# A change to a kernel

A Trainium2 kernel in raw Bass. Each change is traced through the code before it is run; then its result is given, and at the end why.

## The inputs

The reference program's inputs, by name, type and shape:

~~~text
x: float32 [8, 64, 512]
ctx_4096: float32 [8, 1601, 512]
L0_xattn_Wq_d: float32 [512, 64]
L0_xattn_W_qk: float32 [64, 512]
L0_xattn_Wkv_d: float32 [512, 32]
L0_xattn_Wv_u: float32 [32, 512]
L0_attn_freqs_cos: float32 [1, 64]
L0_attn_freqs_sin: float32 [1, 64]
L0_attn_wq: float32 [4096, 512]
L0_attn_wk: float32 [1024, 512]
L0_attn_wv: float32 [1024, 512]
L0_attn_wo: float32 [512, 4096]
L0_attn_k_cache: float32 [128, 32, 8, 128]
L0_attn_v_cache: float32 [128, 32, 8, 128]
L0_attn_block_idx: int32 [16]
L0_ffn_w1: float32 [1792, 512]
L0_ffn_mean_w1: float32 [1792, 512]
L0_ffn_w2: float32 [512, 1792]
L0_ffn_mean_w2: float32 [512, 1792]
L0_ffn_w3: float32 [1792, 512]
L0_ffn_mean_w3: float32 [1792, 512]
~~~

## The kernel

This version passes the check below. Parts that the changes do not touch are left out, as marked.

~~~python
from contextlib import ExitStack
import concourse.bass as bass
from concourse import mybir
F32 = mybir.dt.float32
F32R = mybir.dt.float32r
I32 = mybir.dt.int32
ALU = mybir.AluOpType
ACT = mybir.ActivationFunctionType
AX = mybir.AxisListType
P = 128
BANK = 512
BATCH, SEQ, DIM = 8, 64, 512
TOK = BATCH * SEQ
TT = TOK // P
DC = DIM // P
# ... lines 16 to 31 left out
NH, NKV, HD = 32, 8, 128
REP = NH // NKV
BLOCK, NBLK, TOPK = 32, 128, 16
NSEL = TOPK * BLOCK
ST = NSEL // P
KEYS = NSEL + SEQ
HALF = KEYS // 2
GSCALE = float(HD) ** -0.5
INTER = 1792
CH = INTER // P
# ... lines 42 to 45 left out
def wait(eng, sem, count):
    if isinstance(count, int) and count <= 0:
        return
    eng.wait_ge(sem, count)
def stand_alone(eng, core):
    eng.wait_ge(core.first_stage, 1)
class Core:
    def __init__(self, nc, ctx, arg, out):
        self.nc, self.ctx, self.arg, self.out = nc, ctx, arg, out
        self.psum = ctx.enter_context(nc.psum_tensor("psum", [P, 8, BANK], F32))
# ... lines 56 to 62 stand in the diff
        self.ctx_in = [self.sem(f"ctx_in{i}") for i in range(2)]
        self.first_stage = self.sem("first_stage_reached")
    def sb(self, name, shape, dt=F32, ctx=None):
        return (ctx or self.ctx).enter_context(self.nc.sbuf_tensor(name, shape, dt))
    def sem(self, name, ctx=None):
        return (ctx or self.ctx).enter_context(self.nc.semaphore(name))
class LayerNorm:
    def __init__(self, core, name, ctx, parts=None, exact=None, exact_tokens=0, first_bank=0):
        self.core, self.parts, self.exact, self.exact_tokens, self.first_bank = core, parts, exact, exact_tokens, first_bank
# ... lines 72 to 81 left out
        self.s_tr = core.sem(f"{name}_transposed", ctx)
        self.s_high = core.sem(f"{name}_high_done", ctx)
        self.s_low = core.sem(f"{name}_low_done", ctx)
        self.s_exact = core.sem(f"{name}_exact_done", ctx)
    def turned(self, j):
        return self.core.psum[:, self.first_bank + j, :].rearrange("p (c t) -> p c t", c=DC)
    def normalise(self, dve):
# ... lines 89 to 94 left out
        dve.tensor_scalar(self.rstd[:, :], self.mean_var[:, :, 1], EPS, None, ALU.add).then_inc(self.s_var, 1)
# ... lines 96 to 101 left out
    def root(self, act):
        act.wait_ge(self.s_var, 1)
        act.activation(self.rstd[:, :], self.rstd[:, :], ACT.Sqrt).then_inc(self.s_root, 1)
# ... lines 105 to 111 left out
    def copy_out(self, act):
        for j in range(TT):
            act.wait_ge(self.s_tr, j + 1)
            n = min(P, self.exact_tokens - j * P)
            if n > 0:
                act.activation(self.exact[:, :, j * P:j * P + n], self.turned(j)[:, :, 0:n],
                               ACT.Copy).then_inc(self.s_exact, 1)
            if self.parts:
                act.activation(self.parts[0][:, :, j * P:(j + 1) * P], self.turned(j), ACT.Copy).then_inc(self.s_high, 1)
# ... lines 121 to 127 left out
def load_and_constants(core, w, xn_t):
    nc, arg = core.nc, core.arg
    with ExitStack() as own:
        cos_col = core.sb("cos_col", [P, 1], ctx=own)
        sin_col = core.sb("sin_col", [P, 1], ctx=own)
        swap = core.sb("swap", [P, P], ctx=own)
        turned = core.sb("turned", [P, P], ctx=own)
        diag = core.sb("diag", [P, P], ctx=own)
        norm = LayerNorm(core, "norm1", own, exact=xn_t, exact_tokens=TOK)
        s_in = core.sem("x_in", own)
        s_w = core.sem("weights_in", own)
        s_rot = core.sem("angles_in", own)
# ... lines 140 to 142 left out
        s_step = core.sem("rope_step", own)
        with nc.Block() as block:
            @block.sync
            def _(sp):
# ... lines 147 to 159 left out
            def _(act):
                for col, src in ((cos_col, arg["cos"]), (sin_col, arg["sin"])):
                    for odd in range(2):
                        act.dma_start(col[odd:P:2, 0:1], src.rearrange("a i -> i a")).then_inc(s_rot, 16)
                act.wait_ge(s_zero, 2)
                for base in (0, UW):
                    act.dma_start(w["wv_u"][base:base + LKV, :, 0:XHD],
                                  arg["Wv_u"].rearrange("l (h d) -> l h d", h=XH)).then_inc(s_w, 16)
                norm.root(act)
                norm.copy_out(act)
            @block.tensor
            def _(pe):
                pe.wait_ge(s_mask, 5)
                norm.turn(pe)
            @block.gpsimd
            def _(pool):
# ... lines 176 to 204 left out
            def _(dve):
                dve.wait_ge(s_in, 16)
                norm.normalise(dve)
                dve.wait_ge(s_mask, 7)
                dve.wait_ge(s_rot, 4 * 16)
                dve.tensor_scalar(diag[:, :], core.ident[:, :], cos_col[:, 0:1], None, ALU.mult).then_inc(s_step, 1)
# ... lines 211 to 218 stand in the diff
    sp.dma_start(ctx_nat[par][:, 0:FULL, :],
                 ctx[bass.ds(b, 1), 0:FULL * P, :].rearrange("a (p t) e -> p (a t) e", t=FULL)
                 ).then_inc(core.ctx_in[par], 16)
    sp.dma_start(ctx_nat[par][0:TAIL, FULL, :],
# ... lines 223 to 244 stand in the diff
    for k, pair in enumerate((("w1", "mean_w1"), ("w3", "mean_w3"))):
        for i, name in enumerate(pair):
            sp.dma_start(raw[:, k, i, :], core.arg[name][bass.ds(c * P, P), :]).then_inc(done, 16)
    for i, name in enumerate(("w2", "mean_w2")):
        sp.dma_start(raw[:, 2, i, :].rearrange("p (o n) -> p o n", o=DC),
                     core.arg[name].rearrange("(o p) n -> p o n", p=P)[:, :, bass.ds(c * P, P)]).then_inc(done, 16)
def cross_queries(core, w, xn_t):
    nc = core.nc
    with ExitStack() as own:
# ... lines 254 to 257 left out
        s_hi = core.sem("q_high_done", own)
        s_lo = core.sem("q_low_done", own)
        qt = w["q_t"]
        with nc.Block() as block:
            @block.tensor
            def _(pe):
                for c in range(DC):
                    mm = pe.matmul(core.psum[0:LQ, 4, :], w["wq_d"][:, c, :], xn_t[:, c, :],
                                   start=(c == 0), stop=(c == DC - 1))
                mm.then_inc(s_cq, 1)
                pe.wait_ge(s_cq_sb, 1)
                for h in range(XH):
                    wait(pe, s_lo, h - 3)
                    wait(pe, s_hi, h - 3)
                    pe.matmul(core.psum[0:2 * LKV, h % 4, :], w["w_qk"][:, h, :, :], cq_t[:, :],
                              start=True, stop=True).then_inc(s_q, 1)
            @block.scalar
            def _(act):
                act.wait_ge(s_cq, 1)
                act.activation(cq_t[:, :], core.psum[0:LQ, 4, :], ACT.Copy).then_inc(s_cq_sb, 1)
                for h in range(XH):
                    act.wait_ge(s_q, h + 1)
                    act.activation(qt[0:2 * LKV, :, h, :],
                                   core.psum[0:2 * LKV, h % 4, :].rearrange("p (b n) -> p b n", b=BATCH),
                                   ACT.Copy).then_inc(s_hi, 1)
            @block.vector
            def _(dve):
                for h in range(XH):
                    dve.wait_ge(s_hi, h + 1)
                    dve.tensor_tensor(qt[2 * LKV:SHIFT, :, h, :],
                                      core.psum[0:LKV, h % 4, :].rearrange("p (b n) -> p b n", b=BATCH),
                                      qt[0:LKV, :, h, :],
                                      ALU.subtract).then_inc(s_lo, 1)
                dve.wait_ge(s_lo, XH)
# ... lines 292 to 295 left out
PREP_BANK = [(7, 2)[n % 2] for n in range(len(PREP))]
ACT_PREPS = sum(PREP_ON_ACT)
DVE_PREPS = len(PREP) - ACT_PREPS
PIECES = 4
PIECE_KEYS = (402, 400, 400, 400)
# ... lines 301 to 313 left out
def cross_attention(core, w, own):
    nc, arg, psum = core.nc, core.arg, core.psum
# ... lines 316 to 361 left out
    def run(eng, step):
        for s, back, lead, prep in steps_static:
            step(back, lead, prep, s % 2, s // 2)
        with eng.Fori(1, (BATCH - 2) // 2) as j:
            step(2 * j, 2 * j + 1, 2 * j + 2, 0, j)
            step(2 * j + 1, 2 * j + 2, 2 * j + 3, 1, j)
        for s, back, lead, prep in steps_end:
            step(back, lead, prep, s % 2, s // 2)
    with nc.Block() as block:
# ... lines 371 to 377 left out
            def load(b, par):
                wait(sp, s_prep, len(PREP) * (b - 2) + KT)
                load_context(core, ctx_nat, sp, b, par)
                load_pieces(b)
# ... lines 382 to 530 left out
        def prep_out(eng, on_act, b, par, n):
            kind, t = PREP[n]
            bank = PREP_BANK[n]
            done = s_pact if on_act else s_pdve
# ... lines 535 to 537 left out
            if kind == "turn":
                rows = rows_of(t)
# ... lines 540 to 549 left out
            else:
                tiles = stack_tiles(t)
                width = sum(rows_of(x) for x in tiles)
# ... lines 553 to 555 left out
        def _(act):
            def step(back, lead, prep, par, pair):
                for slot in range(KT):
                    if back is not None:
                        rows = rows_of(slot)
# ... lines 561 to 575 left out
        def _(dve):
            def take_max(b, i):
                qt, piece = divmod(i, PIECES)
                width = PIECE_KEYS[piece] - (piece == PIECES - 1)
# ... lines 580 to 588 left out
            def step(back, lead, prep, par, pair):
# ... lines 590 to 608 left out
                if back is not None:
# ... lines 610 to 620 left out
                    for a in range(2):
                        mm = dve.tensor_tensor(mixed_v[:, 8 * a:8 * a + 8, :], out[a][:, :, 0:XHD],
                                               rden[half_rows, 8 * a:8 * a + 8].unsqueeze(2).to_broadcast(
                                                   [SEQ, 8, XHD]), ALU.mult)
                    mm.then_inc(s_mix, 1)
                    dve.wait_ge(s_mix, back + 1)
                    row = core.x[half_rows, bass.ds(pair, 1), :].rearrange("p a e -> p (a e)")
# ... lines 628 to 797 stand in the diff
    wq_t = [core.sb(f"wq_t_{s}", [P, DC, HD], F32R, ctx=own) for s in ("high", "low")]
    wo_t = [core.sb(f"wo_t_{s}", [P, REP, DIM], F32R, ctx=own) for s in ("high", "low")]
    q_t = [core.sb(f"query_t_{s}", [P, TOK], F32R, ctx=own) for s in ("high", "low")]
    value = [core.sb(f"value_{s}", [P, ST + 1, HD], F32R, ctx=own) for s in ("high", "low")]
    probs = core.sb("head_probs", [P, TT, KEYS], ctx=own)
    probs_t = [core.sb("probs_t_high", [P, ST + 1, TOK], F32R, ctx=own),
               core.sb("probs_t_low", [P, ST, TOK], F32R, ctx=own)]
    mixed_t = [core.sb(f"mixed_t_{s}", [P, REP, TOK], F32R, ctx=own) for s in ("high", "low")]
    neg_max = core.sb("neg_max", [P, TT], ctx=own)
# ... lines 807 to 818 stand in the diff
    def has_weight(g, i):
        return not isinstance(g, int) or REP * g + i < NH - 2
    def run(eng, head):
        for i in range(REP):
            head(0, i, True, i > 0, True)
        with eng.Fori(1, NKV - 1) as g:
            for i in range(REP):
                head(g, i, True, True, True)
        for i in range(REP):
            head(NKV - 1, i, True, True, i < REP - 1)
        head(NKV, 0, False, True, False)
    with nc.Block() as block:
        @block.sync
        def _(sp):
# ... lines 833 to 849 stand in the diff
                    mm = pe.matmul(psum[:, 7, :], wq_t[a][:, c, :], (xh, xl)[b][:, c, :],
# ... lines 851 to 853 left out
            def score(g, n, qt):
                wait(pe, s["exp"], TT * n + qt - 1)
                if qt == 0:
                    pe.wait_ge(s["ql"], n + 1)
                for half in range(2):
                    bank = 2 * (qt % 2) + half
                    keys = bass.ds(g * KEYS + half * HALF, HALF)
                    for step, (a, b) in enumerate(PASSES):
# ... lines 862 to 869 stand in the diff
                    pe.transpose(bank[:, t * P:(t + 1) * P], probs[:, qt, t * P:(t + 1) * P], core.ident[:, :])
                pe.transpose(psum[0:SEQ, 6, qt * P:(qt + 1) * P], probs[:, qt, NSEL:KEYS],
                             core.ident[:, :]).then_inc(s["pt"], 1)
            def mix(last):
                pe.wait_ge(s["taill"], last + 1)
                pe.wait_ge(s["vl"], 2 * ((last // REP) + 1) if isinstance(last, int) else vl_at[0])
                for step, (a, b) in enumerate(PASSES):
                    for t in range(ST):
                        pe.matmul(psum[:, 6, :], value[a][:, t, :], probs_t[b][:, t, :],
                                  start=(step == 0 and t == 0), stop=False)
# ... lines 880 to 886 stand in the diff
                    for step, (a, b) in enumerate(PASSES):
                        mm = pe.matmul(bank, mixed_t[a][:, i, qt * P:(qt + 1) * P], wo_t[b][:, i, :],
# ... lines 889 to 910 stand in the diff
                for qt in range(TT):
                    if this:
# ... lines 913 to 946 stand in the diff
            def head(g, i, this, last, nxt):
                n = REP * g + i
# ... lines 949 to 953 left out
                if last:
                    turned_high(g, i, TT - 1)
                    act.activation(probs_t[0][0:SEQ, ST, :], psum[0:SEQ, 6, :], ACT.Copy).then_inc(s["tailh"], 1)
                if this:
                    exponential(n, TT - 1)
# ... lines 959 to 965 stand in the diff
                    act.wait_ge(s["pv"], n)
                    act.activation(mixed_t[0][:, (i - 1) % REP, :], psum[:, 6, :], ACT.Copy).then_inc(s["ah"], 1)
                if this and i == 0:
# ... lines 969 to 974 left out
                               ACT.Exp, bias=neg_max[:, qt:qt + 1], accum_out=den[:, qt:qt + 1]).then_inc(s["exp"], 1)
# ... lines 976 to 998 stand in the diff
            def values_low(g):
                dve.wait_ge(s["vh"], 2 * g + 2)
                dve.tensor_tensor(value[1][:, 0:ST, :], v_sel[:, :, bass.ds(g * HD, HD)], value[0][:, 0:ST, :],
                                  ALU.subtract).then_inc(s["vl"], 1)
                dve.tensor_tensor(value[1][0:SEQ, ST, :], v_new[0:SEQ, bass.ds(g, 1), :].rearrange("p a d -> p (a d)"),
                                  value[0][0:SEQ, ST, :], ALU.subtract).then_inc(s["vl"], 1)
# ... lines 1005 to 1022 stand in the diff
                    if this:
# ... lines 1024 to 1032 left out
                if last:
                    turned_low(g, i, TT - 1)
                    dve.wait_ge(s["tailh"], n)
                    dve.tensor_tensor(probs_t[0][SEQ:P, ST, :], psum[0:SEQ, 6, :], probs_t[0][0:SEQ, ST, :],
                                      ALU.subtract).then_inc(s["taill"], 1)
                if this:
                    invert(n, TT - 1)
# ... lines 1040 to 1046 stand in the diff
                    dve.wait_ge(s["ah"], n)
                    j = (i - 1) % REP
                    dve.tensor_tensor(mixed_t[1][:, j, :], psum[:, 6, :], mixed_t[0][:, j, :],
                                      ALU.subtract).then_inc(s["al"], 1)
# ... lines 1051 to 1066 stand in the diff
                pool.tensor_copy(value[0][:, 0:ST, :], v_sel[:, :, bass.ds(g * HD, HD)]).then_inc(s["vh"], 1)
                pool.tensor_copy(value[0][:, ST, :],
                                 v_new[:, bass.ds(g, 1), :].rearrange("p a d -> p (a d)")).then_inc(s["vh"], 1)
            def head(g, i, this, last, nxt):
# ... lines 1071 to 1073 left out
                for qt in range(TT):
                    pool.wait_ge(s["rd"], TT * n + qt + 1)
                    pool.tensor_tensor(probs[:, qt, :], probs[:, qt, :], rden[:, qt:qt + 1].to_broadcast([P, KEYS]),
                                       ALU.mult).then_inc(s["norm"], 1)
                if i == 0:
                    wait(pool, s["pv"], n)
                    values(g)
            pool.wait_ge(core.cache_in, 2 * TOPK * 16)
            run(pool, head)
def feed_forward(core, own, norm, ffn, xh, xl):
    nc, arg, psum = core.nc, core.arg, core.psum
# ... lines 1085 to 1091 left out
    w_t = [core.sb(f"ffn_w_t_{s}", [P, 3, DIM], F32R, ctx=own) for s in ("high", "low")]
    gate = core.sb("gate", [P, TOK], ctx=own)
    hidden = core.sb("hidden", [P, TOK], ctx=own)
    hid = [core.sb(f"hidden_{s}", [P, TOK], F32R, ctx=own) for s in ("high", "low")]
# ... lines 1096 to 1113 left out
    turn_bank = (4, 5, 4)
    def run(eng, chunk):
        for c in range(2):
            chunk(c, c % SLOTS)
        with eng.Fori(0, (CH - 5) // SLOTS) as j:
            for k in range(SLOTS):
                chunk(SLOTS * j + 2 + k, (2 + k) % SLOTS)
        for c in range(CH - 3, CH):
            chunk(c, c % SLOTS)
# ... lines 1123 to 1125 left out
    with nc.Block() as block:
        @block.sync
        def _(sp):
            def load(c, par):
                wait(sp, s_quant[2], c - SLOTS + 1)
                wait(sp, s_quant[1], c - SLOTS + 1)
                load_ffn_weights(core, ffn, sp, c, par)
# ... lines 1133 to 1143 left out
        def _(pool):
            def chunk(c, par):
                pool.wait_ge(s_raw[par], 96 // SLOTS * c + 96 - 96 // SLOTS * par)
                wait(pool, s_sign, c)
                pool.tensor_tensor(diff[:, :, :], raw[par][:, :, 0, :], raw[par][:, :, 1, :],
                                   ALU.subtract).then_inc(s_diff, 1)
            pool.memset(ones[:, :], 1.0).then_inc(s_ones, 1)
            run(pool, chunk)
        @block.tensor
        def _(pe):
            def turn(c, k):
                bank = turn_bank[k]
# ... lines 1156 to 1174 left out
            def down(c):
                first, last = isinstance(c, int) and c == 0, isinstance(c, int) and c == CH - 1
# ... lines 1177 to 1204 left out
        def _(act):
# ... lines 1206 to 1210 left out
            def high(c, k):
                act.wait_ge(s_turn[k], c + 1)
                act.activation(w_t[0][:, k, :], psum[:, turn_bank[k], :], ACT.Copy).then_inc(s_wh[k], 1)
# ... lines 1214 to 1234 left out
        def _(dve):
# ... lines 1236 to 1240 left out
            def low(c, k):
                dve.wait_ge(s_wh[k], c + 1)
                dve.tensor_tensor(w_t[1][:, k, :], psum[:, turn_bank[k], :], w_t[0][:, k, :],
                                  ALU.subtract).then_inc(s_wl[k], 1)
# ... lines 1245 to 1275 left out
            for j in range(TT):
                dve.tensor_tensor(core.x[:, j, :], psum[:, j, :], core.x[:, j, :], ALU.add).then_inc(s_x, 1)
def layer(nc, out, **arg):
    with ExitStack() as ctx:
        core = Core(nc, ctx, arg, out)
        with ExitStack() as own:
# ... lines 1282 to 1293 left out
            with ExitStack() as first:
                w["w_qk"] = core.sb("w_qk", [LQ, XH, 2, LKV], ctx=first)
                w["wq_d"] = core.sb("wq_d", [P, DC, LQ], ctx=first)
                xn_t = core.sb("xn_t", [P, DC, TOK], ctx=first)
# ... lines 1298 to 1304 stand in the diff
        }
        with ExitStack() as own:
            k_high = core.sb("k_high", [P, NKV * KEYS], F32R, ctx=own)
            k_low = core.sb("k_low", [P, NKV * KEYS], F32R, ctx=own)
            v_new = core.sb("v_new", [P, NKV, HD], ctx=own)
            xh = core.sb("attn_x_high", [P, DC, TOK], F32R, ctx=own)
# ... lines 1311 to 1328 stand in the diff
            xl = core.sb("ffn_x_low", [P, DC, TOK], F32R, ctx=own)
            ffn["raw"] += [core.sb(f"ffn_raw{i}", [P, 3, 2, DIM], ctx=own) for i in range(1, SLOTS)]
            norm = LayerNorm(core, "norm3", own, parts=(xh, xl))
            feed_forward(core, own, norm, ffn, xh, xl)
INPUTS = {
    "x": "x", "ctx": "ctx_4096", "Wq_d": "L0_xattn_Wq_d", "W_qk": "L0_xattn_W_qk", "Wkv_d": "L0_xattn_Wkv_d",
    "Wv_u": "L0_xattn_Wv_u", "cos": "L0_attn_freqs_cos", "sin": "L0_attn_freqs_sin", "wq": "L0_attn_wq",
    "wk": "L0_attn_wk", "wv": "L0_attn_wv", "wo": "L0_attn_wo", "k_cache": "L0_attn_k_cache",
    "v_cache": "L0_attn_v_cache", "block_idx": "L0_attn_block_idx", "w1": "L0_ffn_w1",
# ... lines 1338 to 1343 stand in the diff
    from concourse import mybir as _mybir
    from concourse.bass_utils import run_bass_kernel_spmd as _run
# ... lines 1346 to 1352 stand in the diff
    out = nc.dram_tensor("out_0_dram", (BATCH, SEQ, DIM), F32, kind="ExternalOutput").ap()
    layer(nc, out, **args)
    r = _run(nc, [arrays], core_ids=[0])
    return r.results[0]["out_0_dram"]
~~~

## The check

Each version is built for the chip and then run in the instruction-level simulator with its race detector on. The run must end, and the outputs must be finite and agree with the reference within bounds. A version can fail by a data race, a semaphore race, a deadlock, NaN or inf, wrong values, a read of memory that it has not written, or a refusal by the build. The simulator fills memory that was never written with NaN and refuses most reads of bytes that still belong to an earlier tile.

## Change 1, to the kernel above

~~~diff
--- before.py
+++ after.py
@@ -56,7 +56,7 @@
         self.x = self.sb("x", [P, TT, DIM])
         self.ident = self.sb("ident", [P, P])
         self.rope = self.sb("rope", [P, P])
-        self.rope_t = self.sb("rope_t", [P, P])
+        self.turn_square = self.sb("turn_square", [P, 1])
         self.abs_sum = self.sb("abs_sum", [P, BATCH, 3])
         self.cache = self.sb("cache", [P, 2, ST, NKV * HD])
         self.cache_in = self.sem("cache_in")
@@ -211,8 +211,11 @@
                 dve.tensor_scalar(turned[:, :], swap[:, :], sin_col[:, 0:1], None, ALU.mult).then_inc(s_step, 1)
                 dve.wait_ge(s_step, 2)
                 dve.tensor_tensor(core.rope[:, :], diag[:, :], turned[:, :], ALU.add).then_inc(s_step, 1)
-                dve.tensor_tensor(core.rope_t[:, :], diag[:, :], turned[:, :], ALU.subtract).then_inc(s_step, 1)
-                dve.wait_ge(s_step, 4)
+                dve.tensor_scalar(cos_col[:, :], cos_col[:, :], cos_col[:, 0:1], GSCALE, ALU.mult, ALU.mult).then_inc(s_step, 1)
+                dve.tensor_scalar(sin_col[:, :], sin_col[:, :], sin_col[:, 0:1], GSCALE, ALU.mult, ALU.mult).then_inc(s_step, 1)
+                dve.wait_ge(s_step, 5)
+                dve.tensor_tensor(core.turn_square[:, :], cos_col[:, :], sin_col[:, :], ALU.add).then_inc(s_step, 1)
+                dve.wait_ge(s_step, 6)
                 dve.wait_ge(norm.s_exact, TT)
 def load_context(core, ctx_nat, sp, b, par):
     ctx = core.arg["ctx"]
@@ -223,22 +226,24 @@
                  ctx[bass.ds(b, 1), FULL * P:NCTX, :].rearrange("a p e -> (a p) e")
                  ).then_inc(core.ctx_in[par], 16)
 def gather_cache(core, sp, index):
+    keys_by_feature = core.cache[:, 0].rearrange("p t c -> p (t c)")
+    width = NKV * BLOCK
     for n in range(TOPK):
         blk = sp.value_load(index[0:1, n:n + 1], min_val=0, max_val=NBLK - 1)
+        sp.dma_start(keys_by_feature[:, n * width:(n + 1) * width],
+                     core.arg["k_cache"][bass.ds(blk, 1)].rearrange("a d c -> (a d) c")).then_inc(core.cache_in, 16)
         rows = slice((n * BLOCK) % P, (n * BLOCK) % P + BLOCK)
-        for k, name in enumerate(("k_cache", "v_cache")):
-            sp.dma_start(core.cache[rows, k, n * BLOCK // P, :],
-                         core.arg[name][bass.ds(blk, 1)].rearrange("a k h d -> (a k) (h d)")
-                         ).then_inc(core.cache_in, 16)
-def load_kv_weights(core, kv, sp, g, par):
-    rows = bass.ds(g * HD, HD)
+        sp.dma_start(core.cache[rows, 1, n * BLOCK // P, :],
+                     core.arg["v_cache"][bass.ds(blk, 1)].rearrange("a k h d -> (a k) (h d)")
+                     ).then_inc(core.cache_in, 16)
+def load_kv_weights(core, kv, sp, g):
     for k, name in enumerate(("wk", "wv")):
-        sp.dma_start(kv["nat"][par][:, k, :], core.arg[name][rows, :]).then_inc(kv["in"][par], 16)
+        sp.dma_start(kv["by_feature"][:, g, k, :], core.arg[name][g]).then_inc(kv["in"][g % 2], 16)
 def load_query_weight(core, qo, sp, g, i):
-    sp.dma_start(qo["wq"][:, i, :], core.arg["wq"][bass.ds(g * (REP * HD) + i * HD, HD), :]).then_inc(qo["wq_in"][i], 16)
+    sp.dma_start(qo["wq"][:, i, :], core.arg["wq"][bass.ds(g * REP + i, 1)].rearrange("a p c -> (a p) c")
+                 ).then_inc(qo["wq_in"][i], 16)
 def load_output_weight(core, qo, sp, g, i):
-    sp.dma_start(qo["wo"][:, i, :, :],
-                 core.arg["wo"].rearrange("(c o) n -> o c n", o=P)[:, :, bass.ds(g * (REP * HD) + i * HD, HD)]
+    sp.dma_start(qo["wo"][:, i, :], core.arg["wo"][bass.ds(g * REP + i, 1)].rearrange("a p c -> (a p) c")
                  ).then_inc(qo["wo_in"][i], 16)
 def load_ffn_weights(core, ffn, sp, c, par):
     raw, done = ffn["raw"][par], ffn["in"][par]
@@ -628,170 +633,107 @@
                     dve.tensor_tensor(row, row, mixed_v.rearrange("p h d -> p (h d)"), ALU.add).then_inc(s_x, 1)
             run(dve, step)
             dve.wait_ge(s_x, BATCH)
-def rotated_keys(core, own, norm, kv, qo, k_sel, xe, k_high, k_low, v_new):
+def rotated_keys(core, own, norm, kv, qo, xe, k_high, k_low, v_new):
     nc, arg, psum = core.nc, core.arg, core.psum
-    kv_nat, s_w = kv["nat"], kv["in"]
-    kv_t = core.sb("kv_weight_t", [P, 2, DC, P], ctx=own)
-    k_group = core.sb("k_group", [P, ST, HD], ctx=own)
-    new_t = core.sb("new_key_t", [P, SEQ], ctx=own)
-    keys_t = core.sb("keys_t", [P, KEYS], ctx=own)
-    s_kg = core.sem("group_keys_placed", own)
-    s_tr = core.sem("kv_weight_turned", own)
-    s_sel = core.sem("group_keys_turned", own)
-    s_kt = core.sem("key_weight_copied", own)
-    s_vt = core.sem("value_weight_copied", own)
+    kv_t, s_w = kv["by_feature"], kv["in"]
+    selected = core.cache[:, 0].rearrange("p t c -> p (t c)").rearrange("p (n g k) -> p n g k", n=TOPK, g=NKV)
     s_new = core.sem("new_key_done", own)
     s_vnew = core.sem("new_value_done", own)
-    s_newsb = core.sem("new_key_copied", own)
     s_vsb = core.sem("new_value_copied", own)
-    s_rot = core.sem("new_key_rotated", own)
-    s_selsb = core.sem("group_keys_copied", own)
-    s_rotsb = core.sem("rotated_copied", own)
     s_back = core.sem("rotated_back", own)
-    s_hi = core.sem("keys_high_done", own)
-    s_lo = core.sem("keys_low_done", own)
+    s_hi = core.sem("selected_high_done", own)
+    s_lo = core.sem("selected_low_done", own)
+    s_nhi = core.sem("new_key_high_done", own)
+    s_nlo = core.sem("new_key_low_done", own)
+    def new_key_bank(g):
+        return g % 2
+    def new_value_bank(g):
+        return 2 + g % 2
+    def selected_bank(g):
+        return 6 + g % 2
+    def selected_keys(g):
+        return slice(g * KEYS, g * KEYS + NSEL)
+    def new_keys(g):
+        return slice(g * KEYS + NSEL, (g + 1) * KEYS)
     with nc.Block() as block:
         @block.sync
         def _(sp):
-            def load(g, par):
-                wait(sp, s_tr, g - 1)
-                load_kv_weights(core, kv, sp, g, par)
-            for g in range(2):
-                load_kv_weights(core, kv, sp, g, g)
+            for g in range(NKV):
+                load_kv_weights(core, kv, sp, g)
             for i in range(REP):
                 load_query_weight(core, qo, sp, 0, i)
                 load_output_weight(core, qo, sp, 0, i)
-            with sp.Fori(1, NKV // 2) as j:
-                load(2 * j, 0)
-                load(2 * j + 1, 1)
-        @block.gpsimd
-        def _(pool):
-            pool.wait_ge(core.cache_in, 2 * TOPK * 16)
-            pool.tensor_copy(k_group[:, :, :], k_sel[:, :, 0:HD]).then_inc(s_kg, 1)
-            with pool.Fori(1, NKV) as g:
-                pool.wait_ge(s_sel, g)
-                pool.tensor_copy(k_group[:, :, :], k_sel[:, :, bass.ds(g * HD, HD)]).then_inc(s_kg, 1)
-        def run(eng, group):
-            group(0, 0, True)
-            group(1, 1, True)
-            with eng.Fori(1, NKV // 2 - 1) as j:
-                group(2 * j, 0, True)
-                group(2 * j + 1, 1, True)
-            group(NKV - 2, 0, True)
-            group(NKV - 1, 1, False)
         @block.tensor
         def _(pe):
-            def turn_weights(g, par):
-                pe.wait_ge(s_w[par], 16 * g + (32 if par == 0 else 16))
-                wait(pe, s_kt, g)
-                wait(pe, s_vt, g)
-                for k in range(2):
-                    for c in range(DC):
-                        mm = pe.transpose(psum[:, k, c * P:(c + 1) * P], kv_nat[par][:, k, c * P:(c + 1) * P],
-                                          core.ident[:, :])
-                mm.then_inc(s_tr, 1)
-            def turn_gathered(g):
-                pe.wait_ge(s_kg, g + 1)
-                wait(pe, s_selsb, g)
-                for t in range(ST):
-                    mm = pe.transpose(psum[:, 2, t * P:(t + 1) * P], k_group[:, t, :], core.ident[:, :])
-                mm.then_inc(s_sel, 1)
-            def group(g, par, more):
-                pe.wait_ge(s_kt, g + 1)
-                wait(pe, s_newsb, g)
+            def rotate_back(g):
+                wait(pe, s_lo, g - 1)
+                pe.matmul(psum[:, selected_bank(g), :].rearrange("p (n k) -> p n k", n=TOPK), core.rope[:, :],
+                          selected[:, :, g, :], start=True, stop=True).then_inc(s_back, 1)
+            def new_token(g):
+                pe.wait_ge(s_w[g % 2], 32 * (g // 2 + 1))
+                wait(pe, s_nlo, g - 1)
                 for c in range(DC):
-                    mm = pe.matmul(psum[:, 3, 0:SEQ], kv_t[:, 0, c, :], xe[:, c, :], start=(c == 0), stop=(c == DC - 1))
+                    mm = pe.matmul(psum[:, new_key_bank(g), 0:SEQ], kv_t[:, g, 0, c * P:(c + 1) * P], xe[:, c, :],
+                                   start=(c == 0), stop=(c == DC - 1))
                 mm.then_inc(s_new, 1)
-                pe.wait_ge(s_vt, g + 1)
-                wait(pe, s_vsb, g)
+                wait(pe, s_vsb, g - 1)
                 for c in range(DC):
-                    mm = pe.matmul(psum[0:SEQ, 4, 0:P], xe[:, c, :], kv_t[:, 1, c, :],
+                    mm = pe.matmul(psum[0:SEQ, new_value_bank(g), 0:P], xe[:, c, :], kv_t[:, g, 1, c * P:(c + 1) * P],
                                    start=(c == 0), stop=(c == DC - 1))
                 mm.then_inc(s_vnew, 1)
-                if more:
-                    turn_weights(g + 1, 1 - par)
-                pe.wait_ge(s_newsb, g + 1)
-                wait(pe, s_rotsb, g)
-                pe.matmul(psum[:, 5, 0:SEQ], core.rope_t[:, :], new_t[:, :], start=True, stop=True).then_inc(s_rot, 1)
-                pe.wait_ge(s_selsb, g + 1)
-                wait(pe, s_lo, 2 * g)
-                pe.matmul(psum[:, 6, :], core.rope[:, :], keys_t[:, 0:NSEL], start=True, stop=True).then_inc(s_back, 1)
-                if more:
-                    turn_gathered(g + 1)
-                pe.wait_ge(s_rotsb, g + 1)
-                pe.matmul(psum[:, 7, 0:SEQ], core.rope[:, :], keys_t[:, NSEL:KEYS],
-                          start=True, stop=True).then_inc(s_back, 1)
-            turn_weights(0, 0)
-            turn_gathered(0)
+            pe.wait_ge(core.cache_in, 2 * TOPK * 16)
+            for g in range(2):
+                rotate_back(g)
             norm.turn(pe)
             pe.wait_ge(norm.s_exact, 1)
-            pe.wait_ge(norm.s_low, TT)
-            run(pe, group)
+            for g in range(NKV):
+                new_token(g)
+                if g + 2 < NKV:
+                    rotate_back(g + 2)
         @block.scalar
         def _(act):
-            def key_weight(g):
-                act.wait_ge(s_tr, g + 1)
-                act.activation(kv_t[:, 0, :, :], psum[:, 0, :].rearrange("p (c t) -> p c t", c=DC),
-                               ACT.Copy).then_inc(s_kt, 1)
-            def gathered(g):
-                act.wait_ge(s_sel, g + 1)
-                act.activation(keys_t[:, 0:NSEL], psum[:, 2, :], ACT.Copy).then_inc(s_selsb, 1)
-            def high(g, n, keys, src):
-                act.wait_ge(s_back, 2 * g + n + 1)
-                act.activation(k_high[:, keys], src, ACT.Copy, scale=GSCALE).then_inc(s_hi, 1)
-            def group(g, par, more):
+            def high(g):
+                act.wait_ge(s_back, g + 1)
+                act.activation(k_high[:, selected_keys(g)], psum[:, selected_bank(g), :], ACT.Copy,
+                               scale=GSCALE).then_inc(s_hi, 1)
+            norm.root(act)
+            for g in range(2):
+                high(g)
+            norm.copy_out(act)
+            for g in range(NKV):
+                act.wait_ge(s_new, g + 1)
+                act.activation(k_high[:, new_keys(g)], psum[:, new_key_bank(g), 0:SEQ], ACT.Copy,
+                               scale=core.turn_square[:, 0:1]).then_inc(s_nhi, 1)
                 act.wait_ge(s_vnew, g + 1)
                 for rows in (slice(0, SEQ), slice(SEQ, 2 * SEQ)):
-                    copied = act.activation(v_new[rows, bass.ds(g, 1), :].rearrange("p a d -> p (a d)"),
-                                            psum[0:SEQ, 4, 0:P], ACT.Copy)
+                    copied = act.activation(v_new[rows, g, :], psum[0:SEQ, new_value_bank(g), 0:P], ACT.Copy)
                 copied.then_inc(s_vsb, 1)
-                if more:
-                    key_weight(g + 1)
-                high(g, 0, bass.ds(g * KEYS, NSEL), psum[:, 6, :])
-                if more:
-                    gathered(g + 1)
-                high(g, 1, bass.ds(g * KEYS + NSEL, SEQ), psum[:, 7, 0:SEQ])
-            norm.root(act)
-            key_weight(0)
-            gathered(0)
-            norm.copy_out(act)
-            run(act, group)
+                if g + 2 < NKV:
+                    high(g + 2)
         @block.vector
         def _(dve):
-            def value_weight(g):
-                dve.wait_ge(s_tr, g + 1)
-                dve.tensor_copy(kv_t[:, 1, :, :], psum[:, 1, :].rearrange("p (c t) -> p c t", c=DC)).then_inc(s_vt, 1)
-            def group(g, par, more):
-                dve.wait_ge(s_new, g + 1)
-                dve.tensor_copy(new_t[:, :], psum[:, 3, 0:SEQ]).then_inc(s_newsb, 1)
-                if more:
-                    value_weight(g + 1)
-                dve.wait_ge(s_rot, g + 1)
-                dve.tensor_copy(keys_t[:, NSEL:KEYS], psum[:, 5, 0:SEQ]).then_inc(s_rotsb, 1)
-                for n, (keys, src) in enumerate(((bass.ds(g * KEYS, NSEL), psum[:, 6, :]),
-                                                 (bass.ds(g * KEYS + NSEL, SEQ), psum[:, 7, 0:SEQ]))):
-                    dve.wait_ge(s_hi, 2 * g + n + 1)
-                    dve.scalar_tensor_tensor(out=k_low[:, keys], in0=src, scalar=GSCALE, in1=k_high[:, keys],
-                                             op0=ALU.mult, op1=ALU.subtract).then_inc(s_lo, 1)
+            def low(g):
+                dve.wait_ge(s_hi, g + 1)
+                dve.scalar_tensor_tensor(out=k_low[:, selected_keys(g)], in0=psum[:, selected_bank(g), :], scalar=GSCALE,
+                                         in1=k_high[:, selected_keys(g)], op0=ALU.mult,
+                                         op1=ALU.subtract).then_inc(s_lo, 1)
             norm.normalise(dve)
-            value_weight(0)
+            for g in range(2):
+                low(g)
             norm.low_parts(dve)
-            run(dve, group)
-            dve.wait_ge(s_lo, 2 * NKV)
-HEAD_FIRST_USE = (0, 10, 16, 22)
+            for g in range(NKV):
+                dve.wait_ge(s_nhi, g + 1)
+                dve.scalar_tensor_tensor(out=k_low[:, new_keys(g)], in0=psum[:, new_key_bank(g), 0:SEQ],
+                                         scalar=core.turn_square[:, 0:1], in1=k_high[:, new_keys(g)], op0=ALU.mult,
+                                         op1=ALU.subtract).then_inc(s_nlo, 1)
+                if g + 2 < NKV:
+                    low(g + 2)
+            dve.wait_ge(s_lo, NKV)
+            dve.wait_ge(s_nlo, NKV)
 QUERY_PARTS = ((range(0, 3), range(3, 4), range(4, 5), range(5, 3 * DC)),
                (range(0, 2), range(2, 3), range(3, 4), range(4, 3 * DC)))
-def weights_missing(g, i, k):
-    if not isinstance(g, int):
-        return 0
-    before = max(REP * g + i - (NH - 2), 0)
-    return before + (1 if k > 4 and REP * g + i >= NH - 2 else 0)
-def turn_use(g, i, k):
-    late = weights_missing(g, i, k)
-    bank = 4 + (k + late) % 2
-    if isinstance(g, int) and g == 0 and i == 0:
-        return (2 if k == 4 else 3), bank
-    return 28 * g + HEAD_FIRST_USE[i] + k - 6 - late, bank
+def turn_bank(qt):
+    return 4 + qt % 2
 def grouped_attention(core, own, qo, ffn, xh, xl, k_high, k_low, v_sel, v_new):
     nc, arg, psum = core.nc, core.arg, core.psum
     wq_nat, wo_nat, wq_in, wo_in = qo["wq"], qo["wo"], qo["wq_in"], qo["wo_in"]
@@ -807,12 +749,11 @@
     den = core.sb("den", [P, TT], ctx=own)
     rden = core.sb("inverse_den", [P, TT], ctx=own)
     names = {
-        "wqt": "query_weight_turned",
-        "wot": "output_weight_turned", "q": "queries_done", "qh": "queries_high_done", "ql": "queries_low_done",
+        "wqh": "query_weight_high_done", "wql": "query_weight_low_done", "woh": "output_weight_high_done",
+        "wol": "output_weight_low_done", "xo": "output_tile_added", "q": "queries_done", "qh": "queries_high_done", "ql": "queries_low_done",
         "s": "head_scores_done", "max": "head_max_done", "exp": "head_probs_done", "rd": "head_den_inverted",
         "norm": "head_probs_scaled", "pt": "head_probs_turned", "th": "turned_high_done", "tl": "turned_low_done",
-        "tailh": "tail_high_done", "taill": "tail_low_done", "wqh": "query_weight_high_done",
-        "woh": "output_weight_high_done", "vh": "value_high_done", "vl": "value_low_done", "pv": "head_mix_done",
+        "tailh": "tail_high_done", "taill": "tail_low_done", "vh": "value_high_done", "vl": "value_low_done", "pv": "head_mix_done",
         "ah": "mix_high_done", "al": "mix_low_done", "o": "output_tile_done",
     }
     s = {k: core.sem(v, own) for k, v in names.items()}
@@ -833,17 +774,13 @@
             load_ffn_weights(core, ffn, sp, 0, 0)
             with sp.Fori(1, NKV) as g:
                 for i in range(REP):
-                    wait(sp, s["wqt"], REP * (g - 1) + i + 1)
+                    wait(sp, s["wql"], REP * (g - 1) + i + 1)
                     load_query_weight(core, qo, sp, g, i)
                     stand_alone(sp, core)
-                    wait(sp, s["wot"], REP * (g - 1) + i + 1)
+                    wait(sp, s["wol"], REP * (g - 1) + i + 1)
                     load_output_weight(core, qo, sp, g, i)
         @block.tensor
         def _(pe):
-            def use_bank(use):
-                before, bank = use
-                wait(pe, s["tl"], before - 1)
-                return psum[:, bank, :]
             def queries(products):
                 for k in products:
                     (a, b), c = PASSES[k // DC], k % DC
@@ -862,8 +799,13 @@
                         mm = pe.matmul(psum[:, bank, 0:HALF], q_t[a][:, qt * P:(qt + 1) * P],
                                        (k_high, k_low)[b][:, keys], start=(step == 0), stop=(step == 2))
                 mm.then_inc(s["s"], 1)
-            def turn_probs(bank, last, qt):
+            def turn_probs(g, i, qt):
+                last = REP * g + i - 1
+                bank = psum[:, turn_bank(qt), :]
                 pe.wait_ge(s["norm"], TT * last + qt + 1)
+                wait(pe, s["tl"], TT * last + qt - 1)
+                if i == 1 and qt < 2:
+                    wait(pe, s["xo"], TT * (g - 1) + qt + 3)
                 if qt == 0:
                     wait(pe, s["al"], last)
                 for t in range(ST):
@@ -880,7 +822,12 @@
                 pe.matmul(psum[:, 6, :], value[0][:, ST, :], probs_t[0][:, ST, :], start=False, stop=False)
                 pe.matmul(psum[:, 6, :], value[1][0:SEQ, ST, :], probs_t[0][0:SEQ, ST, :],
                           start=False, stop=True).then_inc(s["pv"], 1)
-            def output(g, qt, bank):
+            def output(g, qt):
+                bank = psum[:, turn_bank(qt), :]
+                if qt == 0:
+                    pe.wait_ge(s["wol"], REP * g)
+                if qt >= 2:
+                    pe.wait_ge(s["xo"], TT * (g - 1) + qt - 1)
                 for i in range(REP):
                     if i == REP - 1:
                         wait(pe, s["al"], REP * g)
@@ -889,22 +836,6 @@
                                        start=(i == 0 and step == 0), stop=(i == REP - 1 and step == 2))
                 mm.then_inc(s["o"], 1)
             vl_at = [None]
-            def turn_query_weight(g, i, bank):
-                pe.wait_ge(wq_in[i], 16 * (g + 1))
-                for c in range(DC):
-                    mm = pe.transpose(bank[:, c * P:(c + 1) * P], wq_nat[:, i, c * P:(c + 1) * P], core.ident[:, :])
-                mm.then_inc(s["wqt"], 1)
-            def turn_output_weight(g, i):
-                bank = use_bank(turn_use(g, i, 9 if i == 0 else 5))
-                pe.wait_ge(wo_in[i], 16 * (g + 1))
-                for c in range(DC):
-                    mm = pe.transpose(bank[:, c * P:(c + 1) * P], wo_nat[:, i, c, :], core.ident[:, :])
-                mm.then_inc(s["wot"], 1)
-            def weight_turned(g, i):
-                if isinstance(g, int) and g == 0:
-                    return 2 if i == 0 else turn_use(0, i - 1, 4)[0] + 1
-                start = turn_use(g, i, 0)[0]
-                return start - (1 + TT if i == 1 else 1)
             def head(g, i, this, last, nxt):
                 n = REP * g + i
                 vl_at[0] = 2 * g + (2 if i else 0)
@@ -913,34 +844,26 @@
                         score(g, n, qt)
                     if nxt and qt < TT - 1:
                         if qt == 0:
-                            pe.wait_ge(s["tl"], weight_turned(g, i))
+                            pe.wait_ge(s["wql"], n + 2)
                         queries(QUERY_PARTS[i == 0][qt])
                     if last:
-                        turn_probs(use_bank(turn_use(g, i, qt)), n - 1, qt)
+                        turn_probs(g, i, qt)
                 if nxt:
                     queries(QUERY_PARTS[i == 0][TT - 1])
-                if nxt and has_weight(g, i):
-                    turn_query_weight(g + (i + 2) // REP, (i + 2) % REP, use_bank(turn_use(g, i, 4)))
-                if this and i > 0:
-                    turn_output_weight(g, i)
                 if last:
                     mix(n - 1)
                 if i == 0 and last:
                     for qt in range(TT):
-                        output(g, qt, use_bank(turn_use(g, 0, 5 + qt)))
-                if this and i == 0:
-                    turn_output_weight(g, i)
-            turn_query_weight(0, 0, psum[:, 4, :])
-            pe.wait_ge(s["tl"], 1)
+                        output(g, qt)
+            pe.wait_ge(s["wql"], 1)
             queries(range(3 * DC))
-            turn_query_weight(0, 1, psum[:, 5, :])
             run(pe, head)
         @block.scalar
         def _(act):
             flat_high = wq_t[0][:, :, :].rearrange("p c d -> p (c d)")
-            def weight_high(done, count, bank, dst):
-                act.wait_ge(done, count)
-                act.activation(dst, psum[:, bank, :], ACT.Copy).then_inc(s["th"], 1)
+            def query_weight_high(g, i):
+                act.wait_ge(wq_in[i], 16 * (g + 1))
+                act.activation(flat_high, wq_nat[:, i, :], ACT.Copy).then_inc(s["wqh"], 1)
             def queries_high(n):
                 act.wait_ge(s["q"], n + 1)
                 act.activation(q_t[0][:, :], psum[:, 7, :], ACT.Copy).then_inc(s["qh"], 1)
@@ -959,7 +882,7 @@
                 if nxt:
                     queries_high(n + 1)
                 if nxt and has_weight(g, i):
-                    weight_high(s["wqt"], n + 3, turn_use(g, i, 4)[1], flat_high)
+                    query_weight_high(g + (i + 2) // REP, (i + 2) % REP)
                 if this and i > 0:
                     output_weight_high(g, i)
                 if last:
@@ -976,23 +899,22 @@
             def turned_high(g, i, qt):
                 act.wait_ge(s["pt"], TT * (REP * g + i - 1) + qt + 1)
                 act.activation(probs_t[0][:, 0:ST, qt * P:(qt + 1) * P],
-                               psum[:, turn_use(g, i, qt)[1], :].rearrange("p (t q) -> p t q", t=ST),
+                               psum[:, turn_bank(qt), :].rearrange("p (t q) -> p t q", t=ST),
                                ACT.Copy).then_inc(s["th"], 1)
             def output_weight_high(g, i):
-                weight_high(s["wot"], REP * g + i + 1, turn_use(g, i, 9 if i == 0 else 5)[1],
-                            wo_t[0][:, i, :])
-            weight_high(s["wqt"], 1, 4, flat_high)
+                act.wait_ge(wo_in[i], 16 * (g + 1))
+                if i == 0:
+                    wait(act, s["o"], TT * g)
+                act.activation(wo_t[0][:, i, :], wo_nat[:, i, :], ACT.Copy).then_inc(s["woh"], 1)
+            query_weight_high(0, 0)
             queries_high(0)
-            weight_high(s["wqt"], 2, 5, flat_high)
+            query_weight_high(0, 1)
             run(act, head)
         @block.vector
         def _(dve):
-            def high_count(g, i, k):
-                outputs_to_come = TT if i == 0 and k < 5 else 0
-                return 24 * g + HEAD_FIRST_USE[i] + k - 5 + outputs_to_come - weights_missing(g, i, k)
-            def weight_low(count, bank, dst, high):
-                dve.wait_ge(s["th"], count)
-                dve.tensor_tensor(dst, psum[:, bank, :], high, ALU.subtract).then_inc(s["tl"], 1)
+            def query_weight_low(g, i):
+                dve.wait_ge(s["wqh"], REP * g + i + 1)
+                dve.tensor_tensor(flat_wq(1), wq_nat[:, i, :], flat_wq(0), ALU.subtract).then_inc(s["wql"], 1)
             def queries_low(n):
                 dve.wait_ge(s["qh"], n + 1)
                 dve.tensor_tensor(q_t[1][:, :], psum[:, 7, :], q_t[0][:, :], ALU.subtract).then_inc(s["ql"], 1)
@@ -1005,18 +927,18 @@
             def flat_wq(a):
                 return wq_t[a][:, :, :].rearrange("p c d -> p (c d)")
             def turned_low(g, i, qt):
-                dve.wait_ge(s["th"], high_count(g, i, qt))
+                dve.wait_ge(s["th"], TT * (REP * g + i - 1) + qt + 1)
                 dve.tensor_tensor(probs_t[1][:, 0:ST, qt * P:(qt + 1) * P],
-                                  psum[:, turn_use(g, i, qt)[1], :].rearrange("p (t q) -> p t q", t=ST),
+                                  psum[:, turn_bank(qt), :].rearrange("p (t q) -> p t q", t=ST),
                                   probs_t[0][:, 0:ST, qt * P:(qt + 1) * P], ALU.subtract).then_inc(s["tl"], 1)
             def invert(n, qt):
                 dve.wait_ge(s["exp"], TT * n + qt + 1)
                 wait(dve, s["norm"], TT * (n - 1) + qt + 1)
                 dve.reciprocal(rden[:, qt:qt + 1], den[:, qt:qt + 1]).then_inc(s["rd"], 1)
             def output_weight_low(g, i):
-                k = 9 if i == 0 else 5
-                weight_low(high_count(g, i, k), turn_use(g, i, k)[1],
-                           wo_t[1][:, i, :], wo_t[0][:, i, :])
+                dve.wait_ge(s["woh"], REP * g + i + 1)
+                dve.tensor_tensor(wo_t[1][:, i, :], wo_nat[:, i, :], wo_t[0][:, i, :],
+                                  ALU.subtract).then_inc(s["wol"], 1)
             def head(g, i, this, last, nxt):
                 n = REP * g + i
                 for qt in range(TT):
@@ -1040,7 +962,7 @@
                 if nxt:
                     queries_low(n + 1)
                 if nxt and has_weight(g, i):
-                    weight_low(high_count(g, i, 4), turn_use(g, i, 4)[1], flat_wq(1), flat_wq(0))
+                    query_weight_low(g + (i + 2) // REP, (i + 2) % REP)
                 if this and i > 0:
                     output_weight_low(g, i)
                 if last:
@@ -1051,16 +973,16 @@
                 if i == 0 and last:
                     for qt in range(TT):
                         dve.wait_ge(s["o"], TT * (g - 1) + qt + 1)
-                        dve.tensor_tensor(core.x[:, qt, :], psum[:, turn_use(g, 0, 5 + qt)[1], :],
-                                          core.x[:, qt, :], ALU.add).then_inc(s["tl"], 1)
+                        dve.tensor_tensor(core.x[:, qt, :], psum[:, turn_bank(qt), :],
+                                          core.x[:, qt, :], ALU.add).then_inc(s["xo"], 1)
                 if this and i == 0:
                     output_weight_low(g, i)
                     values_low(g)
-            weight_low(1, 4, flat_wq(1), flat_wq(0))
+            query_weight_low(0, 0)
             queries_low(0)
-            weight_low(2, 5, flat_wq(1), flat_wq(0))
+            query_weight_low(0, 1)
             run(dve, head)
-            dve.wait_ge(s["tl"], turn_use(NKV, 0, 4 + TT)[0] + 1)
+            dve.wait_ge(s["xo"], TT * NKV)
         @block.gpsimd
         def _(pool):
             def values(g):
@@ -1298,7 +1220,7 @@
                 load_and_constants(core, w, xn_t)
                 cross_queries(core, w, xn_t)
             cross_attention(core, w, own)
-        k_sel, v_sel = core.cache[:, 0], core.cache[:, 1]
+        v_sel = core.cache[:, 1]
         ffn = {
             "raw": [core.sb("ffn_raw0", [P, 3, 2, DIM])],
             "in": [core.sem(f"ffn_raw_in{i}") for i in range(SLOTS)],
@@ -1311,18 +1233,18 @@
             xl = core.sb("attn_x_low", [P, DC, TOK], F32R, ctx=own)
             qo = {
                 "wq": core.sb("wq_nat", [P, REP, DIM], ctx=own),
-                "wo": core.sb("wo_nat", [P, REP, DC, HD], ctx=own),
+                "wo": core.sb("wo_nat", [P, REP, DIM], ctx=own),
                 "wq_in": [core.sem(f"query_weight_in{i}", own) for i in range(REP)],
                 "wo_in": [core.sem(f"output_weight_in{i}", own) for i in range(REP)],
             }
             with ExitStack() as first:
                 kv = {
-                    "nat": [core.sb(f"kv_weight{i}", [P, 2, DIM], ctx=first) for i in range(2)],
+                    "by_feature": core.sb("kv_weight", [P, NKV, 2, DIM], ctx=first),
                     "in": [core.sem(f"kv_weight_in{i}", first) for i in range(2)],
                 }
                 xe = core.sb("new_tokens", [P, DC, SEQ], ctx=first)
                 norm = LayerNorm(core, "norm2", first, parts=(xh, xl), exact=xe, exact_tokens=SEQ, first_bank=3)
-                rotated_keys(core, first, norm, kv, qo, k_sel, xe, k_high, k_low, v_new)
+                rotated_keys(core, first, norm, kv, qo, xe, k_high, k_low, v_new)
             grouped_attention(core, own, qo, ffn, xh, xl, k_high, k_low, v_sel, v_new)
         with ExitStack() as own:
             xh = core.sb("ffn_x_high", [P, DC, TOK], F32R, ctx=own)
@@ -1338,6 +1260,14 @@
     "mean_w1": "L0_ffn_mean_w1", "w2": "L0_ffn_w2", "mean_w2": "L0_ffn_mean_w2", "w3": "L0_ffn_w3",
     "mean_w3": "L0_ffn_mean_w3",
 }
+def heads_by_feature(a):
+    return a.reshape(-1, HD, DC, P).transpose(0, 3, 2, 1).reshape(-1, P, DIM)
+def output_by_head(a):
+    return a.T.reshape(NH, HD, DIM)
+def keys_by_feature(a):
+    return a.transpose(0, 3, 2, 1).reshape(NBLK, HD, NKV * BLOCK)
+LAYOUTS = {"wk": heads_by_feature, "wv": heads_by_feature, "wq": heads_by_feature, "wo": output_by_head,
+           "k_cache": keys_by_feature}
 def kernel(**inputs):
     import numpy as _np
     import concourse.bacc as _bacc
@@ -1346,7 +1276,10 @@
     nc = _bacc.Bacc("TRN2", target_bir_lowering=False, num_devices=1)
     arrays, args = {}, {}
     for short, name in INPUTS.items():
-        a = _np.ascontiguousarray(inputs[name])
+        a = inputs[name]
+        if short in LAYOUTS:
+            a = LAYOUTS[short](_np.asarray(a))
+        a = _np.ascontiguousarray(a)
         arrays[f"in_{name}_dram"] = a
         args[short] = nc.dram_tensor(f"in_{name}_dram", a.shape, _mybir.dt.from_np(a.dtype),
                                      kind="ExternalInput").ap()
~~~

### Trace

1. The diff, in order.
- Core: `rope_t` [P,P] becomes `turn_square` [P,1].
- Constants: `cos_col` and `sin_col` are squared and scaled in place, then summed; `s_step` runs to 6.
- `gather_cache`: keys arrive by feature, 256 columns per block. Weight loaders use host layouts; the kv loads share `kv["in"][g % 2]`.
- `rotated_keys`: the Pool work, weight turns and rotate-forward are gone. Banks are 0/1 new key, 2/3 new value, 6/7 selected keys. New semaphores are `s_nhi` and `s_nlo`; `pe.wait_ge(norm.s_low, TT)` is removed.
- `grouped_attention`: weight turns are removed; `turn_bank(qt)`, `wql`, `woh`, `wol` and `xo` are introduced.
- `layer` and host: `wo_nat` becomes [P,REP,DIM], `kv_weight` is [P,8,2,512], and the layout functions are added.

2. Constants. The increments are diag 1, turned 2, rope 3, cosine 4, sine 5. The in-place squares follow `dve.wait_ge(s_step, 2)`, so diag and turned have finished reading the columns. `dve.wait_ge(s_step, 5)` precedes the sum and 6 closes it. With T the signed swap scaled by sine, (D+T)(D−T) is cos²+sin² on the diagonal when both members of a pair share an angle, which the even and odd loads `col[odd:P:2, 0:1]` give. `turn_square` therefore carries rotate, rotate back and GSCALE.

3. Layouts. `k_cache` transposed (0,3,2,1) gives [block, d, head, key], 8·32 = 256 columns per block. Sixteen blocks fill 4096, which is ST·1024. The view `(n g k)` then selects [128,16,32] = 512 keys for head g. `wk` becomes [head, feature-in-chunk, chunk·d], so `kv_t[:, g, 0, c*P:(c+1)*P]` has features on partitions, as `xe[:, c, :]` does. `wo` transposed to [32,128,512] puts head features on partitions. All of these match their consumers.

4. Space in the stage with the large kv buffer. Per partition, the visible buffers are about: x 8 KiB, cache 32, ffn_raw0 12, k_high and k_low 36, v_new 4, xh and xl 16, wq and wo 16, kv 32, xe 1. That is roughly 157 KiB plus small constants and the norm's unprinted buffers, against about 208 usable. No shortage can be shown.

5. Start of `rotated_keys`, PE. `pe.wait_ge(core.cache_in, 2 * TOPK * 16)` waits for 512, the total of all 32 gathers, so the selected keys have landed. `rotate_back(0)` waits on `s_lo` ≥ −1, skipped, and writes bank 6; `rotate_back(1)` writes bank 7. Next on PE is `norm.turn(pe)`. The norm is built with `first_bank=3`, and `turned(j)` is `psum[:, self.first_bank + j, :]` with j from 0 to TT−1 = 3. Its banks are 3, 4, 5 and 6.

6. Question: can the transpose for j=3 enter bank 6 before the readers of `rotate_back(0)` have finished? Those readers are ACT's `high(0)`, which signals `s_hi`, and DVE's `low(0)`, which signals `s_lo`. On PE, `s_lo` is waited on only in `rotate_back`, whose first effective wait is g=2 (count 1), after `norm.turn`. The body of `turn` is left out, but it receives only `pe`, and LayerNorm does not hold `s_lo` or `s_hi`, which are created in `rotated_keys`.

7. Could a norm semaphore order it indirectly? DVE runs `norm.normalise(dve)`, then `low(0)`, `low(1)`, then `norm.low_parts(dve)`. Anything signalled within `normalise` precedes `low(0)` and says nothing of it. Low parts need the turned banks, so `turn` cannot await all of them; an early low-part signal between j's would be needed to cover `low(0)`, and `turn` of j=3 into its own bank has no consumer before it to ask for that. On ACT, `norm.root(act)` precedes `high(0)`, so its signal does not cover `high(0)` either. The printed code gives PE no wait on either reader.

8. First trip in time: the gathered keys have had a stage to arrive, so bank 6 holds head 0's keys early. DVE finishes normalising, and the turn of the last tile becomes ready just as `low(0)` starts reading bank 6. The Trainium skill's page on PSUM says that TensorE writing and VectorE reading one bank and quadrant at once raises a collision and returns wrong data to the reader. Here the contents are replaced as well. This is an unordered pair on the same bytes.

9. Bank 3 next. `new_token(1)` writes `psum[0:SEQ, 3, 0:P]` with `s_vsb` ≥ 0 skipped. Bank 3 also holds `turned(0)`. Of the norm's semaphores, PE after the turn waits only on `norm.s_exact` ≥ 1, the j=0 exact copy; the removed `norm.s_low` wait covered ACT's high copy and DVE's low part. Those readers, and `new_token(0)`'s writes, leave bank 3 unordered too: a second race. Moreover, `xe` is complete at `s_exact` 1, since 64 tokens lie in tile 0.

10. Weight semaphores. SP issues all 16 kv loads without waiting; `in[0]` receives heads 0, 2, 4 and 6, to 128. `pe.wait_ge(s_w[g % 2], 32 * (g // 2 + 1))` asks 32 for head 0. The Trainium skill's DMA page says that in-flight DMAs sharing a semaphore let later completions fill an earlier count. That wait can be met by head 2's increments, a semaphore fault. PE reaches it only after `norm.turn` and `s_exact`, later than step 8.

11. Grouped attention, briefly. Probability turns in banks 4/5 wait on `tl` at TT·last+qt−1, which is the drain of the tile two earlier. Outputs for qt ≥ 2 wait on `xo`, and at i=1 the first two turns wait on `xo` for TT(g−1)+3 and +4. Outputs qt=0 and 1 follow `mix`, whose `taill` comes after the head's last `turned_low` on DVE, and both banks are drained. Counts of `wql` reach n+2 before head n+1's queries, consistent with two primed weights. No further fault appears here.

12. Weighing. No wait cycle is visible before step 6. The unordered reuse of bank 6 exists on every schedule and comes first; bank 3 and the shared kv semaphore follow. The forecast is a report of a data race on PSUM, with the semaphore race as the chief alternative.

Verdict before the run: it fails with a data race (chance of passing: 4 in 100).

### Result

The version failed with a data race.

~~~text
PsumBankConflict: PSUM bank conflict (core 0): PE WRITE(psum) and the earlier DVE READ(psum) both use PSUM bank 6, partitions 0-31, and nothing orders them: the earlier instruction is DVE instruction #451 and engine PE is only synchronized with DVE instructions through #450.
Prior Instruction I-4604 : DVE TensorScalarPtr wait:S[selected_high_done]>=1 out=[dt.float32r@k_low_set:[[4608, 128], [1, 512]]] in=[dt.float32@psum_set+3072:[[4096, 128], [1, 512]], 0.08838834764831845, dt.float32r@k_high_set:[[4608, 128], [1, 512]]] op0=AluOpType.mult reverse0=False op1=AluOpType.subtract reverse1=False apply_transpose=False is_tensor_scalar_addr=False is_scalar_tensor_tensor=True is_tensor_tensor_scan=False negate_second_output=False  update:S[selected_low_done]++1
Current Instruction I-4410 :  PE Matmult wait:S[norm2_normed_done]>=4 out=[dt.float32@psum_set+3072:[[4096, 128], [1, 128]]] in=[dt.float32@ident_set:[[128, 128], [1, 128]], dt.float32@norm2_normed_set+1536:[[2048, 128], [1, 128]]] start_tensor_calc=True stop_tensor_calc=True is_transpose=True tile_size=(128, 128) tile_position=(0, 0) 
~~~

## Trying a fix

Steps 5 to 7 found it: PE I-4410 turns tile 3 into bank 6 while DVE #451, `low(0)`, may read it; PE knows DVE only through #450. The norm needs banks 2 to 5. For the faults of steps 9 and 10 the patch takes the `norm.s_low` wait and one weight semaphore per head.

~~~diff
--- before.py
+++ after.py
@@ -239,5 +239,5 @@
 def load_kv_weights(core, kv, sp, g):
     for k, name in enumerate(("wk", "wv")):
-        sp.dma_start(kv["by_feature"][:, g, k, :], core.arg[name][g]).then_inc(kv["in"][g % 2], 16)
+        sp.dma_start(kv["by_feature"][:, g, k, :], core.arg[name][g]).then_inc(kv["in"][g], 16)
 def load_query_weight(core, qo, sp, g, i):
     sp.dma_start(qo["wq"][:, i, :], core.arg["wq"][bass.ds(g * REP + i, 1)].rearrange("a p c -> (a p) c")
@@ -671,5 +671,5 @@
                           selected[:, :, g, :], start=True, stop=True).then_inc(s_back, 1)
             def new_token(g):
-                pe.wait_ge(s_w[g % 2], 32 * (g // 2 + 1))
+                pe.wait_ge(s_w[g], 32)
                 wait(pe, s_nlo, g - 1)
                 for c in range(DC):
@@ -687,4 +687,5 @@
             norm.turn(pe)
             pe.wait_ge(norm.s_exact, 1)
+            pe.wait_ge(norm.s_low, TT)
             for g in range(NKV):
                 new_token(g)
@@ -1241,8 +1242,8 @@
                 kv = {
                     "by_feature": core.sb("kv_weight", [P, NKV, 2, DIM], ctx=first),
-                    "in": [core.sem(f"kv_weight_in{i}", first) for i in range(2)],
+                    "in": [core.sem(f"kv_weight_in{i}", first) for i in range(NKV)],
                 }
                 xe = core.sb("new_tokens", [P, DC, SEQ], ctx=first)
-                norm = LayerNorm(core, "norm2", first, parts=(xh, xl), exact=xe, exact_tokens=SEQ, first_bank=3)
+                norm = LayerNorm(core, "norm2", first, parts=(xh, xl), exact=xe, exact_tokens=SEQ, first_bank=2)
                 rotated_keys(core, first, norm, kv, qo, xe, k_high, k_low, v_new)
             grouped_attention(core, own, qo, ffn, xh, xl, k_high, k_low, v_sel, v_new)
~~~

Norm tiles take banks 2 to 5, apart from selected keys in 6 and 7. The restored wait holds new values out of banks 2 and 3 until the low parts are done; DVE reaches those without any new token, so no cycle appears. Each head's two weight loads make exactly 32. Six more semaphores are a small risk. A fault hidden in grouped attention or in left-out norm lines is the larger one, though the printed counts of `tl`, `xo`, `wql` and `wol` agree. Chance of passing: 87 in 100.

The patched version passed the check.

The run confirms the patched version as a whole; it was not run on a chip. The patch cures the bank 6 fault, but `pe.wait_ge(norm.s_low, TT)`, which guards the new values in banks 2 and 3, also holds back the new keys in banks 0 and 1, which the norm does not use. "The norm needs banks 2 to 5" is too strong: a wait for `s_lo` ≥ 1 before `norm.turn(pe)` also orders the turn after `low(0)`'s read of bank 6, and the restored `norm.s_low` wait then orders `rotate_back(2)` after the norm's readers. No run tested the weight semaphores or restored wait alone.

## Why change 1 failed

The Trainium skill's PSUM page gives the rule: a TensorE write and a VectorE read must not overlap in one bank and quadrant. In the starting kernel the selected keys' matmul came after the turn, behind `pe.wait_ge(norm.s_low, TT)`. A chip could be harmed: a collision returns wrong data, and the turn overwrites keys that `low(0)` still needs.

The trace in hindsight. The forecast was right, and step 6 decided it. Steps 6 and 7 rested on the left-out body of `turn`; the message settles what orders its last tile: PE is synchronized with DVE only through #450, the instruction before `low(0)`, and the transpose itself waits on `norm2_normed_done`.

Step 1 is false where it counts `woh` as introduced: the old `names` table already listed it. Step 9 is false where it says "`new_token(0)`'s writes, leave bank 3 unordered": those writes go to banks 0 and 2. Its race of `new_token(1)` with the readers of `turned(0)` stands in the code, but the message does not report it. The patched version still shares banks 2 and 3 between the norm and the new values, and waits on `norm.s_low` first.

The trace did not name the overwrite by `rotate_back(2)`: in the failing version it writes bank 6 after waiting on `s_lo` ≥ 1, with no printed wait for the readers of `turned(3)`. The message does not report that either. In the patched version the norm no longer uses bank 6.

To carry over. When work is moved ahead of a phase that uses a range of PSUM banks, list that phase's banks from its first bank and tile count. For each shared bank, find the wait on its last reader, and check what a removed wait used to cover.
